# A change to a kernel

A Trainium2 kernel in raw Bass. Each change is traced through the code before it is run; then its result is given, and at the end why.

## The inputs

The reference program's inputs, by name, type and shape:

~~~text
x: float32 [8, 128, 128]
ctx_1024: float32 [8, 128, 128]
L0_attn_in_proj_w: float32 [512, 128]
L0_attn_conv_w: float32 [256, 1, 4]
L0_attn_conv_bias: float32 [256]
L0_attn_x_proj_w: float32 [40, 256]
L0_attn_dt_proj_w: float32 [256, 8]
L0_attn_dt_proj_bias: float32 [256]
L0_attn_A_log: float32 [256, 16]
L0_attn_D_skip: float32 [256]
L0_attn_convb_w: float32 [256, 1, 4]
L0_attn_convb_bias: float32 [256]
L0_attn_x_proj_b_w: float32 [40, 256]
L0_attn_dt_proj_b_w: float32 [256, 8]
L0_attn_dt_proj_b_bias: float32 [256]
L0_attn_A_b_log: float32 [256, 16]
L0_attn_D_b_skip: float32 [256]
L0_attn_out_proj_w: float32 [128, 256]
L0_xattn_Wq: float32 [128, 128]
L0_xattn_Wk: float32 [128, 128]
L0_xattn_Wv: float32 [128, 128]
L0_xattn_Wo: float32 [128, 128]
L0_ffn_gate_w: float32 [128, 8]
L0_ffn_w1: float32 [8, 128, 512]
L0_ffn_w2: float32 [8, 512, 128]
~~~

## The kernel

This version passes the check below. Parts that the changes do not touch are left out, as marked.

~~~python
from contextlib import ExitStack
import concourse.bass as bass
from concourse import mybir
F32 = mybir.dt.float32
BF16 = mybir.dt.bfloat16
U32 = mybir.dt.uint32
ALU = mybir.AluOpType
ACT = mybir.ActivationFunctionType
AX = mybir.AxisListType
P = 128
BANK = 512
EPS = 1e-5
def decoder_layer_kernel(nc, x, ctx_1024, in_proj_w, conv_w, conv_bias, x_proj_w, dt_proj_w, dt_proj_bias,
                         A_log, D_skip, convb_w, convb_bias, x_proj_b_w, dt_proj_b_w, dt_proj_b_bias,
                         A_b_log, D_b_skip, out_proj_w, Wq, Wk, Wv, Wo, gate_w, w1, w2, out):
    B, S, D = x.shape
    T = B * S
    TH = T // 2
    HB = B // 2
    DI = in_proj_w.shape[0] // 2
# ... lines 21 to 31 left out
    RING = 4
    STEPS = 2 * N
    DA_BANKS, HT_BANK, Y_BANK = 3, 3, 5
    HEADS = 16
# ... lines 36 to 43 stand in the diff
    CAP = 160
    EXTRA = CAP - P
    PER_B = P // EXTRA
    SLOTS = E * CAP
    ST = SLOTS // P
    ROW = D + 2
    SCALE = float(DH) ** -0.5
    assert S == P and D == P and TH == BANK and NH == 2 and CH * S == 2 * BANK
    d_slots = nc.dram_tensor("dispatched_tokens", (SLOTS, ROW), F32).ap()
    out_rows = out.rearrange("b s d -> (b s) d")
    d_b = nc.dram_tensor("b_rows", (2, N, T), F32).ap()
    with ExitStack() as ctx:
        def sb(name, shape, dt=F32):
            return ctx.enter_context(nc.sbuf_tensor(name, shape, dt))
        def sem(name):
            return ctx.enter_context(nc.semaphore(name))
        bank = ctx.enter_context(nc.psum_tensor("bank", [P, 8, BANK], F32))
        ident = sb("ident", [P, P])
# ... lines 62 to 76 left out
        gate = sb("gate", [P, E])
# ... lines 78 to 95 left out
        arena = sb("arena", [P, 12, T])
# ... lines 97 to 100 left out
        x1 = x_tok
        x2 = rows[:, :, :].rearrange("p a t -> p (a t)")[:, 0:B * ROW].rearrange("p (b d) -> p b d", d=ROW)
        b_bc = k_flat.rearrange("p (c t) -> p c t", t=T)
# ... lines 104 to 110 stand in the diff
        route_b = sb("route_b", [P, 8, B])
        zeros = sb("zeros", [P, ROW])
        tri = sb("tri", [P, P], BF16)
        ones = sb("ones", [P, P], BF16)
        route_mask_bf = sb("route_mask_bf", [P, B, E], BF16)
        rev_e = sb("rev_e", [P, B, E])
        slot_u = sb("slot_u", [P, B], U32)
# ... lines 118 to 123 stand in the diff
        u_pre = arena[:, 6:8, :]
        soft = [[(arena[:, 2 * h, :], arena[:, 2 * h + 1, :]) for h in range(NH)],
                [(arena[:, 10 + h, :], early[:, T * h:T * h + T]) for h in range(NH)]]
# ... lines 127 to 135 left out
        prob = [arena[:, c, :].rearrange("p (h k) -> p h k", h=CH) for c in range(3)]
        probT = [arena[:, 3 + c, :].rearrange("p (h k) -> p h k", h=CH) for c in range(2)]
        avT = [arena[:, 6, BANK * c:BANK * c + BANK] for c in range(2)]
# ... lines 139 to 145 stand in the diff
        hid = [arena[:, 4 + e, 0:FC * CAP].rearrange("p (c s) -> p c s", c=FC) for e in range(2)]
        y_tile = arena[:, 6:8, :].rearrange("p a t -> p (a t)")[:, 0:ST * D].rearrange("p (j d) -> p j d", d=D)
        res3 = arena[:, 10:12, :].rearrange("p a t -> p (a t)")[:, 0:ST * D].rearrange("p (j d) -> p j d", d=D)
# ... lines 149 to 153 left out
        x_in, win_in, small_in, wout_in = sem("x_in"), sem("win_in"), sem("small_in"), sem("wout_in")
        conv_w_in, small_gp_in = sem("conv_w_in"), sem("small_gp_in")
        ctx_in, attn_w_in, moe_w_in = sem("ctx_in"), sem("attn_w_in"), sem("moe_w_in")
        full = [sem(f"bank{i}_full") for i in range(8)]
        read = [sem(f"bank{i}_read") for i in range(8)]
        dve, act, pool = sem("dve_steps"), sem("act_steps"), sem("pool_steps")
        ident_ok, consts_ok, dtw_ok, pads_ok = sem("ident_ok"), sem("consts_ok"), sem("dtw_ok"), sem("pads_ok")
        wk_ok, diag_ok, head_mask_ok = sem("wk_ok"), sem("diag_ok"), sem("head_mask_ok")
        b_rows_out, a_exp, a_ok = sem("b_rows_out"), sem("a_exp"), sem("a_ok")
        xpad_ok, conv_ok, silu_ok = sem("xproj_pad_ok"), sem("conv_ok"), sem("silu_ok")
        one_rows_ok, abs_ok, exp_abs_ok = sem("one_rows_ok"), sem("abs_ok"), sem("exp_abs_ok")
        rest_ok, log_ok, delta_ok = sem("rest_ok"), sem("log_ok"), sem("delta_ok")
        du_ok, edge_ok = sem("du_ok"), sem("edge_ok")
        b_in = [sem(f"b_row_in{k}") for k in range(RING)]
        dA_ok, dBx_ok, scanned = sem("dA_ok"), sem("dBx_ok"), sem("scanned")
        turned, acc_ok, part_ok, added = sem("turned"), sem("acc_ok"), sem("y_part_ok"), sem("added")
        var_ok, rstd_ok, x1_ok, x2_ok = sem("var_ok"), sem("rstd_ok"), sem("x1_ok"), sem("x2_ok")
        exp_ok = sem("exp_ok")
        av_half = sem("av_half")
        v_zero = sem("v_zero")
        gate_d, gate_exp, route_mask = sem("gate_shifted"), sem("gate_exp"), sem("route_mask")
        slots_ok, zero_ok, dispatched = sem("slots_ok"), sem("zero_ok"), sem("dispatched")
        LOADS = ((E, ST), (0, 1), (1, 2), (2, 4), (4, E))
# ... lines 177 to 183 stand in the diff
        plan += [("u1_0", 4), ("u1_1", 5), ("z00", 6), ("z01", 7), ("z10", 0), ("z11", 1)]
        plan += [("x1_0", 2), ("x1_1", 3), ("c0", 0), ("d100", 5), ("d101", 6), ("d110", 7), ("d111", 4), ("c1", 1), ("skip", 3)]
        scan_from = len(plan)
# ... lines 187 to 208 stand in the diff
            plan += [(f"eoT{e - 1}", 5)] if 1 <= e <= E else []
            plan += [(f"eo{e - 2}", 6)] if e >= 2 else []
            plan += [(f"eo{E + (e - 2) // PER_B}", 7)] if e >= 2 and (e - 2) % PER_B == 0 else []
        where, before, holder, uses = {}, {}, [None] * 8, [0] * 8
# ... lines 213 to 221 left out
        def wait_read(eng, name):
            i, n = where[name]
            eng.wait_ge(read[i], n + 1)
        def to_fill(pe, name):
            for old in before[name]:
                wait_read(pe, old)
            return bank[:, where[name][0], :]
        def filled(name, last):
            last.then_inc(full[where[name][0]], 1)
        def to_read(eng, name):
            i, n = where[name]
            eng.wait_ge(full[i], n + 1)
            return bank[:, i, :]
# ... lines 235 to 241 stand in the diff
            return slice(HB * g, HB * g + HB)
        def tiles(ap, n):
            return ap.rearrange("p (a c) -> p a c", a=n)
# ... lines 245 to 258 left out
        def _(sp):
            sp.dma_start(x_tok[:, :, :], x.rearrange("b s d -> s b d")).then_inc(x_in, 16)
            sp.dma_start(win, in_proj_w.rearrange("(c p) d -> p c d", p=P)).then_inc(win_in, 16)
# ... lines 262 to 264 left out
            for dr in range(2):
# ... lines 266 to 269 left out
                sp.dma_start(xproj[:, dr, :], xp).then_inc(small_in, 16)
            sp.dma_start(wout, out_proj_w).then_inc(wout_in, 16)
            for n, w in enumerate((Wq, Wk, Wv, Wo)):
                sp.dma_start(wqkvo[:, n, :], w).then_inc(attn_w_in, 16)
            sp.dma_start(ctx_tok[:, :, :], ctx_1024.rearrange("b s d -> s b d")).then_inc(ctx_in, 16)
            sp.dma_start(gate[:, :], gate_w).then_inc(moe_w_in, 16)
            sp.dma_start(w1_sb[:, :, :], w1.rearrange("e d f -> d e f")).then_inc(moe_w_in, 16)
            sp.dma_start(w2_sb[:, :, :, :], w2.rearrange("e (c p) d -> p e c d", p=P)).then_inc(moe_w_in, 16)
            sp.wait_ge(consts_ok, 1)
            sp.dma_start(d_slots.rearrange("(j p) d -> p j d", p=P),
                         zeros[:, :].unsqueeze(1).to_broadcast([P, ST, ROW])).then_inc(zero_ok, 16)
            for g in range(STEPS):
                dr, n = g // N, g % N
                if g in (0, RING):
                    now = g // RING
                    for th in range(2):
                        wait_read(sp, f"x{now}_{th}")
                    sp.dma_start(d_b[now], rows[B0:B0 + N, now, :]).then_inc(b_rows_out, 16)
                if n == 0:
                    sp.wait_ge(b_rows_out, 16 * (dr + 1))
                if g >= RING:
                    sp.wait_ge(dBx_ok, NH * (g - RING) + NH)
                sp.dma_start(b_bc[:, g % RING, :], d_b[dr, n:n + 1, :].to_broadcast([P, T])).then_inc(b_in[g % RING], 16)
            sp.wait_ge(dispatched, 16 * B)
            d_xe = d_slots.rearrange("(j p) d -> p j d", p=P)
            for k, (first, last) in enumerate(LOADS):
                sp.dma_start(xe[:, first:last, :], d_xe[:, first:last, :]).then_inc(xe_in[k], 16)
            sp.wait_ge(alone_ok, B)
            sp.dma_start(out.rearrange("b s d -> s b d"), y_alone).then_inc(alone_out, 16)
            sp.wait_ge(alone_out, 16)
            sp.wait_ge(stored, 16 * ST)
        @block.gpsimd
        def _(gp):
            steps = [0]
            def link(ins):
                steps[0] += 1
                ins.then_inc(pool, 1)
                gp.wait_ge(pool, steps[0])
# ... lines 308 to 318 left out
            gp.memset(xT[:, :, PAD + S:SP], 0.0).then_inc(pads_ok, 1)
            link(gp.memset(dtw[:, :, :, :], 0.0))
            gp.memset(xi[:, :, 0:PAD], 0.0).then_inc(pads_ok, 1)
            gp.memset(xi[:, :, PAD + S:SP], 0.0).then_inc(pads_ok, 1)
            gp.memset(xprojT[:, :, :, :], 0.0).then_inc(xpad_ok, 1)
            gp.wait_ge(small_gp_in, 16 * 6)
            for j in range(2 * NH):
                last = gp.tensor_copy(dtw[:, :, :, QUAD * j:QUAD * j + R + 1], dt_in[:, :, :, :])
# ... lines 327 to 332 stand in the diff
                             pattern=[[1, P]], channel_multiplier=-1).then_inc(consts_ok, 1)
            gp.iota(rev_e[:, :, :], pattern=[[0, B], [-1, E]], base=E, channel_multiplier=0,
# ... lines 335 to 340 left out
            def add_log_1(h):
# ... lines 342 to 344 left out
                gp.tensor_tensor(delta[:, 1, h, :], delta[:, 1, h, :], soft[1][h][1], ALU.add).then_inc(delta_ok, 1)
            def weigh_u1(h):
                gp.wait_ge(delta_ok, NH + h + 1)
                gp.tensor_tensor(du[:, 1, h, :], delta[:, 1, h, :], uT[:, 1, h, :], ALU.mult).then_inc(du_ok, 1)
            def dbx_step(g, dr):
# ... lines 350 to 353 left out
                for h in range(NH):
# ... lines 355 to 357 left out
                    gp.tensor_tensor(dBx[g % 2][h], du[:, dr, h, :], b_bc[:, g % RING, :], ALU.mult).then_inc(dBx_ok, 1)
# ... lines 359 to 364 left out
            def rstd_of(norm, g, first, last):
                gp.wait_ge(var_ok, B * norm + last)
                link(gp.tensor_scalar(rstd[:, first:last], moments[:, first:last, 1], EPS, None, ALU.add))
                gp.tensor_tensor(rstd[:, first:last], rstd[:, first:last], neg_half[:, first:last],
                                 ALU.pow).then_inc(rstd_ok, 1)
            gp.wait_ge(dA_ok, 4 * STEPS)
            gp.memset(v_pad[:, :, :, DH + 1:32], 0.0).then_inc(v_zero, 1)
            gp.memset(v_pad[:, :, :, DH:DH + 1], 1.0).then_inc(v_zero, 1)
            for g in range(2):
# ... lines 374 to 406 stand in the diff
                was_read(name, sc.activation(dst, rearranged(to_read(sc, name)), func, **how))
            evacuate("xT1", xT[:, group(1), PAD:PAD + S], lambda ap: tiles(ap, HB))
# ... lines 409 to 413 left out
            sc.activation(a_neg[:, :, :, :], a_log[:, :, :, :], ACT.Exp).then_inc(a_exp, 1)
# ... lines 415 to 420 left out
            def silu_second(dr, th):
                sc.wait_ge(conv_ok, 2 * dr + th + 1)
                sc.activation(uT[:, dr, 1, half(th)], u_pre[:, dr, half(th)], ACT.Silu,
                              bias=col(dr, 1)).then_inc(silu_ok, 1)
            def copy_rows(dr, th):
                src = to_read(sc, f"x{dr}_{th}")
# ... lines 427 to 429 left out
            def exp_abs(dr, h):
                e, _ = soft[dr][h]
                for th in range(2):
                    sc.activation(e[:, half(th)], to_read(sc, f"d{dr}{h}{th}"), ACT.Abs).then_inc(abs_ok, 1)
# ... lines 434 to 488 left out
            def weigh(g, b):
# ... lines 490 to 493 left out
                at = DI * (b % 2)
                sc.activation(y_part[:, p, at:at + DI], hT(g, b), ACT.Copy,
                              scale=c_col[:, dr, b, n:n + 1]).then_inc(part_ok, 1)
# ... lines 497 to 521 left out
            for g in range(2):
                sc.wait_ge(head_mask_ok, 1)
                src = tiles(to_read(sc, f"k{g}"), HB)
                for j in range(GH):
                    last = sc.activation(k_maskT[:, group(g), j, :], src, ACT.Copy, scale=head_mask[:, j:j + 1])
# ... lines 527 to 568 stand in the diff
                evacuate(f"xeT{e}", xeT[e % 2], lambda ap: ap[:, 0:CAP])
            copy_xe(0)
            for e in range(E):
# ... lines 572 to 574 left out
                if e >= 2:
                    to_read(sc, f"eoT{e - 2}")
# ... lines 577 to 582 stand in the diff
                return pe.transpose(dst, src, ident[0:src.shape[0], 0:src.shape[0]])
            def turn_group(name, sources):
# ... lines 585 to 588 left out
            def keep_busy(k, times):
                for _ in range(times):
                    turn(bank[:, k, 0:P], ident[:, :])
# ... lines 592 to 708 left out
            for g in range(STEPS):
# ... lines 710 to 718 left out
                if 2 <= g < 2 + 4 * PAIRS and g % 2 == 0:
                    at = g // 2 - 1
# ... lines 721 to 750 left out
            def turn_x1(g):
                pe.wait_ge(x1_ok, HB * (g + 1))
# ... lines 753 to 757 left out
            for g in range(2):
# ... lines 759 to 762 left out
                for b in range(HB):
                    t0 = TH * g + S * b
# ... lines 765 to 770 stand in the diff
                wait_read(pe, f"k{b // HB}")
                wait_read(pe, f"q{b // HB}")
# ... lines 773 to 777 left out
            def turn_probs(i):
                pe.wait_ge(exp_ok, i + 1)
                to_fill(pe, f"pT{i}")
                for h in range(CH):
                    last = turn(bank[:, 4 + h // 4, S * (h % 4):S * (h % 4) + S], prob[i % 3][:, h, :])
                filled(f"pT{i}", last)
            def weigh_values(i):
                b, c = i // 2, i % 2
                wait_read(pe, f"v{b // HB}")
                wait_read(pe, f"pT{i}")
                dst = bank[:, where[f"av{b}"][0], :] if c else to_fill(pe, f"av{b}")
                for h in range(CH * c, CH * c + CH):
                    g, j = h // GH, h % GH
                    last = pe.matmul(dst[32 * j:32 * j + 32, S * g:S * g + S], v_pad[:, b, h, :],
                                     probT[c][:, h % CH, :], start=True, stop=True)
                if not c:
                    last.then_inc(av_half, 1)
                else:
                    filled(f"av{b}", last)
            def turn_values(b):
                wait_read(pe, f"av{b}")
                dst = to_fill(pe, f"avq{b}")
                for g in range(HEADS // GH):
                    last = turn(dst[:, S * g:S * g + S], avT[b % 2][:, S * g:S * g + S])
                filled(f"avq{b}", last)
            def turn_out(b):
                wait_read(pe, f"avq{b}")
                dst = to_fill(pe, f"oT{b}")
                filled(f"oT{b}", turn(dst[:, 0:S], o_tok[b % 2]))
            def project_out(b):
# ... lines 808 to 826 stand in the diff
                first, last_b = ROUTES[g]
                many = last_b - first
                pe.wait_ge(consts_ok, 5)
                pe.wait_ge(route_mask, g + 1)
                dst = to_fill(pe, f"count{g}")
                masks = route_mask_bf[:, :, :].rearrange("p b e -> p (b e)")
                pe.matmul(dst[:, 0:many * E], tri[:, :], masks[:, E * first:E * last_b], start=True, stop=False,
                          skip_group_check=True)
                for ago in range(1, last_b):
                    skipped = max(ago - first, 0)
                    last = pe.matmul(dst[:, E * skipped:E * many], ones[:, :],
                                     masks[:, E * (first + skipped - ago):E * (last_b - ago)],
                                     start=False, stop=(ago == last_b - 1), skip_group_check=True)
                filled(f"count{g}", last)
            pe.wait_ge(v_zero, 2)
            turn_x1(0)
            queries(0)
            turn_x1(1)
# ... lines 845 to 866 stand in the diff
                pe.wait_ge(xe_in[[k for k, (first, last) in enumerate(LOADS) if first <= e < last][0]], 16)
                dst = to_fill(pe, f"xeT{e}")
# ... lines 869 to 872 left out
            for e in range(E + 2):
                if e < E:
                    wait_read(pe, f"xeT{e}")
                    to_fill(pe, f"h{e}")
                    for c in range(FC):
                        at = (BANK // 2) * (c % 2)
# ... lines 879 to 891 left out
                if e >= 2:
                    done, k = e - 2, E + (e - 2) // PER_B
                    at = EXTRA * (done % PER_B)
# ... lines 895 to 902 left out
        def _(ve):
            steps = [0]
            def link(ins):
                steps[0] += 1
                ins.then_inc(dve, 1)
                ve.wait_ge(dve, steps[0])
            def evacuate(name, dst, rearranged=lambda ap: ap):
                was_read(name, ve.tensor_copy(dst, rearranged(to_read(ve, name))))
# ... lines 911 to 917 left out
            def conv(dr, th):
                pre = tiles(u_pre[:, dr, half(th)], HB)
                wait_read(ve, f"xi{th}")
                for k in range(K):
                    off = k if dr == 0 else 2 * PAD - k
                    src, tap = xi[:, group(th), off:off + S], cw[:, dr, 1, k:k + 1]
# ... lines 924 to 932 left out
            src = to_read(ve, "xproj")
# ... lines 934 to 954 left out
            def add_rest(dr, h):
# ... lines 956 to 960 left out
                for th in range(2):
                    ve.wait_ge(abs_ok, 2 * NH * dr + 2 * h + th + 1)
                    src = to_read(ve, f"d{dr}{h}{th}")
# ... lines 964 to 1024 left out
            for th in range(2):
                for h in range(NH):
                    wait_read(ve, f"z{h}{th}")
                    src = to_read(ve, f"yT{h}{th}")
                    was_read(f"yT{h}{th}", ve.tensor_tensor(yzT[:, h, half(th)], src, szT[:, h, half(th)], ALU.mult))
            def moments_of(res, b):
# ... lines 1031 to 1037 stand in the diff
            for g in range(2):
                src = tiles(to_read(ve, f"o{g}"), HB)
                was_read(f"o{g}", ve.tensor_tensor(res1[:, group(g), :], src, x_tok[:, group(g), :], ALU.add))
# ... lines 1041 to 1047 left out
            def add_residual(b):
                src = to_read(ve, f"wo{b}")
                was_read(f"wo{b}", ve.tensor_tensor(res2[:, b, :], src[:, 0:D], x1[:, b, :], ALU.add))
            def shift_scores(i):
                c = i % 2
                to_read(ve, f"s{i}")
                src = bank[:, 2 * c:2 * c + 2, :].rearrange("p a (j k) -> p (a j) k", j=GH)
                if i >= 3:
                    to_read(ve, f"pT{i - 3}")
                if i >= 2:
                    wait_read(ve, f"s{i - 2}")
                steps[0] += 1
                ve.tensor_reduce(rmax[:, c, :], src, AX.X, ALU.max).then_inc(dve, 1)
                max_done = steps[0]
                if i % 2 == 1 and i >= 7:
                    add_residual(i // 2 - 3)
                ve.wait_ge(dve, max_done)
                was_read(f"s{i}", ve.tensor_tensor(prob[i % 3], src, rmax[:, c, :].unsqueeze(2).to_broadcast([P, CH, S]),
# ... lines 1066 to 1071 stand in the diff
                was_read(f"avq{b}", ve.tensor_tensor(o_tok[b % 2].rearrange("p (h e) -> p h e", h=HEADS),
                                                     by_head[:, :, 0:DH],
                                                     inv_sum[:, :].unsqueeze(2).to_broadcast([P, HEADS, DH]), ALU.mult))
            def over_e(ap, many):
                return ap.unsqueeze(2).to_broadcast([P, many, E])
            def choose_expert(g):
                bs = slice(*ROUTES[g])
                many = bs.stop - bs.start
                top, chosen = (route_b[:, k, bs] for k in (0, 1))
# ... lines 1081 to 1093 stand in the diff
                chosen, total, shift, place, over, slot = (route_b[:, k, bs] for k in range(1, 7))
                e_exp, scratch = route[:, 1, bs, :], route[:, 2, bs, :]
                link(ve.tensor_scalar(shift, chosen, float(EXTRA - P), float(P - EXTRA * E), ALU.mult, ALU.add))
                ve.wait_ge(gate_exp, g + 1)
                link(ve.tensor_reduce(total, e_exp, AX.X, ALU.add))
                ve.reciprocal(x2[:, bs, D], total).then_inc(slots_ok, 1)
                ve.wait_ge(route_mask, g + 1)
                counts = tiles(to_read(ve, f"count{g}")[:, 0:many * E], many)
                was_read(f"count{g}", ve.tensor_tensor(scratch, counts, route_mask_bf[:, bs, :], ALU.mult))
                wait_read(ve, f"count{g}")
                link(ve.tensor_reduce(place, scratch, AX.X, ALU.add))
                ve.scalar_tensor_tensor(slot, chosen, -float(EXTRA), place, ALU.mult, ALU.add)
                ve.tensor_scalar(over, place, float(CAP), float(4 * SLOTS), ALU.is_gt, ALU.mult)
# ... lines 1107 to 1166 stand in the diff
        "L0_attn_A_b_log", "L0_attn_D_b_skip", "L0_attn_out_proj_w", "L0_xattn_Wq", "L0_xattn_Wk", "L0_xattn_Wv",
        "L0_xattn_Wo", "L0_ffn_gate_w", "L0_ffn_w1", "L0_ffn_w2"]
def kernel(**inputs):
# ... lines 1170 to 1184 left out
~~~

## The check

Each version is built for the chip and then run in the instruction-level simulator with its race detector on. The run must end, and the outputs must be finite and agree with the reference within bounds. A version can fail by a data race, a semaphore race, a deadlock, NaN or inf, wrong values, a read of memory that it has not written, or a refusal by the build. The simulator fills memory that was never written with NaN and refuses most reads of bytes that still belong to an earlier tile.

## Change 1, to the kernel above

~~~diff
--- before.py
+++ after.py
@@ -36,8 +36,7 @@
     DH = D // HEADS
     GH = 4
     CH = 8
-    LAST = 2 * B + 6
-    ROUTES = ((0, B - 2), (B - 2, B))
+    ROUTES = ((0, B // 2), (B // 2, B))
     E = gate_w.shape[1]
     F = w1.shape[2]
     FC = F // P
@@ -104,7 +103,11 @@
         stats = sb("stats", [P, B, 6])
         moments = sb("moments", [P, B, 2])
         rstd = sb("rstd", [P, B])
-        neg_half = sb("neg_half", [P, ST])
+        neg_half = sb("neg_half", [P, B])
+        eps = sb("eps", [P, 1])
+        std = sb("std", [P, B])
+        centre = sb("centre", [P, P])
+        gate_c = sb("gate_centred", [P, E])
         rmax = sb("rmax", [P, 2, CH])
         inv_sum = sb("inv_sum", [P, HEADS])
         route = sb("route", [P, 3, B, E])
@@ -118,6 +121,7 @@
         token_u = sb("token_u", [P, ST], U32)
         tile_stats = sb("tile_stats", [P, ST, 6])
         tile_moments = sb("tile_moments", [P, ST, 2])
+        tile_std = sb("tile_std", [P, ST])
         tile_rstd = sb("tile_rstd", [P, ST])
         wk = arena[:, 8, :].rearrange("p (a k d) -> p a k d", a=2, k=K)
         xi = arena[:, 4:6, :].rearrange("p a t -> p (a t)")[:, 0:B * SP].rearrange("p (b s) -> p b s", b=B)
@@ -139,7 +143,7 @@
         o_tok = [arena[:, 7, S * c:S * c + S] for c in range(2)]
         oT = [arena[:, 7, S * c:S * c + S] for c in range(2, 4)]
         res2 = arena[:, 8, :].rearrange("p (b d) -> p b d", b=B)
-        x2T = arena[:, 9, :]
+        rawT = arena[:, 9, :]
         xe = arena[:, 0:2, :].rearrange("p a t -> p (a t)")[:, 0:ST * ROW].rearrange("p (j d) -> p j d", d=ROW)
         xeT = [arena[:, 2, CAP * k:CAP * k + CAP] for k in range(2)]
         eoT = [arena[:, 9, CAP * k:CAP * k + CAP] for k in range(2)]
@@ -177,7 +181,8 @@
         xe_in = [sem(f"xe_in{k}") for k in range(len(LOADS))]
         alone_ok, alone_out, stored = sem("alone_ok"), sem("alone_out"), sem("stored")
         token_ok, tile_var_ok = sem("token_ok"), sem("tile_var_ok")
-        tile_rstd_ok, tile_ok = sem("tile_rstd_ok"), sem("tile_ok")
+        tile_std_ok, tile_ok = sem("tile_std_ok"), sem("tile_ok")
+        centre_ok, std_ok = sem("centre_ok"), sem("std_ok")
         plan = [("xT0", 0), ("xT1", 1), ("winT", 2), ("wkT0", 3), ("xi0", 5), ("xi1", 6), ("xproj", 7), ("dtw", 2)]
         plan += [("u0_0", 0), ("wkT1", 4), ("u0_1", 1), ("x0_0", 5), ("x0_1", 6), ("qkv", 3), ("woutT", 4)]
         plan += [(f"d0{h}{th}", 2 * h + th) for h in range(NH) for th in range(2)]
@@ -187,22 +192,24 @@
         plan += [(f"y{p}", Y_BANK + p) for p in range(PAIRS)]
         plan += [(f"yT{h}{th}", 2 * th + h) for th in range(2) for h in range(NH)]
         plan += [("ctxT0", 6), ("ctxT1", 7)]
-        plan += [("o0", 4), ("o1", 5), ("k0", 0), ("v0", 1), ("k1", 2), ("v1", 3)]
+        plan += [("o0", 4), ("o1", 5), ("k0", 0), ("v0", 1), ("k1", 2), ("v1", 3), ("centred", 5)]
         plan += [("x1T0", 6), ("q0", 4), ("x1T1", 7), ("s0", 0, 2), ("q1", 7), ("s1", 2, 2)]
-        for i in range(LAST):
+        for i in range(2 * B):
             if 1 <= i < 2 * B - 1:
                 plan += [(f"s{i + 1}", 2 * ((i + 1) % 2), 2)]
-            if i % 2 == 1 and 5 <= i < 2 * B + 5:
+            if i % 2 == 1 and i >= 5:
                 plan += [(f"avq{i // 2 - 2}", 7)]
-            if i % 2 == 0 and 6 <= i < 2 * B + 6:
+            if i % 2 == 0 and i >= 6:
                 plan += [(f"oT{i // 2 - 3}", 7)]
-            if 1 <= i < 2 * B + 1:
+            if i >= 1:
                 plan += [(f"pT{i - 1}", 4, 2)]
-            if i % 2 == 0 and 2 <= i < 2 * B + 2:
+            if i % 2 == 0 and i >= 2:
                 plan += [(f"av{i // 2 - 1}", 6)]
-            if i % 2 == 0 and 6 <= i < 2 * B + 6:
+            if i % 2 == 0 and i >= 6:
                 plan += [(f"wo{i // 2 - 3}", 7)]
-        plan += [("x2T0", 0, 2), ("logits0", 2), ("count0", 2), ("x2T1", 3), ("logits1", 0), ("count1", 1), ("xeT0", 0)]
+        plan += [("raw0", 0), ("logits0", 1), (f"oT{B - 3}", 7), (f"pT{2 * B - 1}", 4, 2), (f"av{B - 1}", 6), ("count0", 2)]
+        plan += [(f"avq{B - 2}", 3), (f"avq{B - 1}", 0), (f"wo{B - 3}", 7), (f"oT{B - 2}", 1), (f"oT{B - 1}", 2)]
+        plan += [(f"wo{B - 2}", 3), (f"wo{B - 1}", 4), ("raw1", 5), ("logits1", 1), ("count1", 2), ("xeT0", 0)]
         for e in range(E + 2):
             plan += [(f"h{e}", 1 + 2 * (e % 2), 2)] if e < E else []
             plan += [(f"xeT{e + 1}", 0)] if e < E - 1 else []
@@ -235,7 +242,7 @@
         def was_read(name, last):
             last.then_inc(read[where[name][0]], 1)
         TILES = [(h, q) for q in range(2) for h in range(NH)]
-        FINISH = ((0, 1), (2, 3, E), (4, 5), (6,), (7, E + 1))
+        DONE = [j for e in range(E) for j in ((e, E + e // PER_B) if e % PER_B == PER_B - 1 else (e,))]
         def half(th):
             return slice(TH * th, TH * th + TH)
         def group(g):
@@ -327,6 +334,8 @@
             last.then_inc(dtw_ok, 1)
             gp.memset(zeros[:, :], 0.0).then_inc(consts_ok, 1)
             gp.memset(neg_half[:, :], -0.5).then_inc(consts_ok, 1)
+            gp.memset(eps[:, :], EPS).then_inc(centre_ok, 1)
+            gp.tensor_scalar(centre[:, :], ident[:, :], -1.0 / D, None, ALU.add).then_inc(centre_ok, 1)
             gp.memset(ones[:, :], 1.0).then_inc(consts_ok, 1)
             link(gp.memset(tri[:, :], 1.0))
             gp.affine_select(out=tri[:, :], in_=tri[:, :], compare_op=ALU.is_ge, fill=0.0, base=0,
@@ -374,33 +383,26 @@
                 rstd_of(0, g, HB * g, HB * g + HB)
             gp.iota(x2[:, :, D + 1:ROW], pattern=[[-S, B], [0, 1]], base=T, channel_multiplier=-1,
                     allow_small_or_imprecise_dtypes=True).then_inc(token_ok, 1)
-            for g, (first, last) in enumerate(ROUTES):
-                rstd_of(1, g, first, last)
+            rstd_of(1, 0, *ROUTES[0])
             gp.wait_ge(zero_ok, 16)
             gp.wait_ge(token_ok, 1)
             for g, (first, last) in enumerate(ROUTES):
                 gp.wait_ge(slots_ok, 2 * (g + 1))
                 for b in range(first, last):
+                    if b == 2:
+                        rstd_of(1, 1, *ROUTES[1])
+                    gp.wait_ge(x2_ok, b + 1)
                     gp.indirect_dma_start(d_slots, bass.IndirectOffsetOnAxis(slot_u[:, b:b + 1], 0), x2[:, b, :], None,
                                           bounds_check=SLOTS - 1, oob_is_err=False).then_inc(dispatched, 16)
-            rstd_of(2, 0, 0, B)
             for k in range(len(LOADS)):
                 gp.wait_ge(xe_in[k], 16)
             gp.tensor_scalar(token_u[:, :], xe[:, :, D + 1], -1.0, float(T), ALU.mult, ALU.add).then_inc(token_ok, 1)
             gp.wait_ge(token_ok, 2)
             gp.wait_ge(alone_out, 16)
-            done = 0
-            for tiles_now in FINISH:
-                done += len(tiles_now)
-                gp.wait_ge(tile_var_ok, done)
-                first, last = done - len(tiles_now), done
-                link(gp.tensor_scalar(tile_rstd[:, first:last], tile_moments[:, first:last, 1], EPS, None, ALU.add))
-                gp.tensor_tensor(tile_rstd[:, first:last], tile_rstd[:, first:last], neg_half[:, first:last],
-                                 ALU.pow).then_inc(tile_rstd_ok, 1)
-                for at, j in enumerate(tiles_now):
-                    gp.wait_ge(tile_ok, first + at + 1)
-                    gp.indirect_dma_start(out_rows, bass.IndirectOffsetOnAxis(token_u[:, j:j + 1], 0), y_tile[:, first + at, :],
-                                          None, bounds_check=T - 1, oob_is_err=False).then_inc(stored, 16)
+            for n, j in enumerate(DONE):
+                gp.wait_ge(tile_ok, n + 1)
+                gp.indirect_dma_start(out_rows, bass.IndirectOffsetOnAxis(token_u[:, j:j + 1], 0), y_tile[:, j, :],
+                                      None, bounds_check=T - 1, oob_is_err=False).then_inc(stored, 16)
         @block.scalar
         def _(sc):
             def evacuate(name, dst, rearranged=lambda ap: ap, func=ACT.Copy, **how):
@@ -527,42 +529,54 @@
                 was_read(f"k{g}", last)
                 evacuate(f"v{g}", v_pad[:, group(g), :, 0:DH].rearrange("p b h e -> p (b h) e"),
                          lambda ap: tiles(ap, HB * HEADS))
+            evacuate("centred", gate_c[:, :], lambda ap: ap[:, 0:E])
             evacuate("q0", qT[:, half(0)])
             evacuate("x1T1", x1T[:, half(1)])
             def route_exp(g):
                 bs = slice(*ROUTES[g])
                 sc.wait_ge(gate_d, g + 1)
                 sc.activation(route[:, 1, bs, :], route[:, 0, bs, :], ACT.Exp).then_inc(gate_exp, 1)
-            for i in range(LAST):
-                if 1 <= i < 2 * B + 1:
-                    c = i - 1
-                    to_read(sc, f"pT{c}")
-                    if c >= 2:
-                        if c % 2:
-                            to_read(sc, f"av{c // 2 - 1}")
-                        else:
-                            sc.wait_ge(av_half, c // 2)
-                    was_read(f"pT{c}", sc.activation(probT[c % 2].rearrange("p h k -> p (h k)"),
-                                                     bank[:, 4:6, :].rearrange("p a t -> p (a t)"), ACT.Copy))
-                if i < 2 * B:
-                    wait_read(sc, f"s{i}")
-                    sc.activation(prob[i % 3], prob[i % 3], ACT.Exp, scale=SCALE).then_inc(exp_ok, 1)
-                if i % 2 == 1 and 3 <= i < 2 * B + 3:
-                    b = i // 2 - 1
-                    if b >= 2:
-                        to_read(sc, f"avq{b - 2}")
-                    evacuate(f"av{b}", avT[b % 2])
-                if i % 2 == 1 and 5 <= i < 2 * B + 5:
-                    b = i // 2 - 2
-                    if b >= 2:
-                        to_read(sc, f"wo{b - 2}")
-                    evacuate(f"oT{b}", oT[b % 2], lambda ap: ap[:, 0:S])
-            to_read(sc, "x2T0")
-            was_read("x2T0", sc.activation(x2T[:, 0:S * ROUTES[0][1]],
-                                           bank[:, 0:2, :].rearrange("p a t -> p (a t)")[:, 0:S * ROUTES[0][1]], ACT.Copy))
+            def copy_probs(c):
+                to_read(sc, f"pT{c}")
+                if c >= 2:
+                    if c % 2:
+                        to_read(sc, f"av{c // 2 - 1}")
+                    else:
+                        sc.wait_ge(av_half, c // 2)
+                was_read(f"pT{c}", sc.activation(probT[c % 2].rearrange("p h k -> p (h k)"),
+                                                 bank[:, 4:6, :].rearrange("p a t -> p (a t)"), ACT.Copy))
+            def copy_values(b):
+                if b >= 2:
+                    to_read(sc, f"avq{b - 2}")
+                evacuate(f"av{b}", avT[b % 2])
+            def copy_out(b):
+                if b >= 2:
+                    to_read(sc, f"wo{b - 2}")
+                evacuate(f"oT{b}", oT[b % 2], lambda ap: ap[:, 0:S])
+            for i in range(2 * B):
+                if i >= 1:
+                    copy_probs(i - 1)
+                wait_read(sc, f"s{i}")
+                sc.activation(prob[i % 3], prob[i % 3], ACT.Exp, scale=SCALE).then_inc(exp_ok, 1)
+                if i % 2 == 1 and i >= 3:
+                    copy_values(i // 2 - 1)
+                if i % 2 == 1 and i >= 5:
+                    copy_out(i // 2 - 2)
+            copy_probs(2 * B - 1)
             route_exp(0)
-            evacuate("x2T1", x2T[:, S * ROUTES[1][0]:T], lambda ap: ap[:, 0:T - S * ROUTES[1][0]])
+            copy_values(B - 1)
+            copy_out(B - 2)
+            copy_out(B - 1)
+            evacuate("raw1", rawT[:, half(1)])
             route_exp(1)
+            sc.preload_act_table(ACT.Sqrt)
+            sc.wait_ge(centre_ok, 1)
+            sc.wait_ge(var_ok, 3 * B)
+            sc.activation(std[:, :], moments[:, :, 1], ACT.Sqrt, bias=eps[:, :]).then_inc(std_ok, 1)
+            def root_of_tile(n):
+                j = DONE[n]
+                sc.wait_ge(tile_var_ok, n + 1)
+                sc.activation(tile_std[:, j:j + 1], tile_moments[:, j, 1:2], ACT.Sqrt, bias=eps[:, :]).then_inc(tile_std_ok, 1)
             def copy_xe(e):
                 if e >= 2:
                     to_read(sc, f"h{e - 2}")
@@ -577,6 +591,12 @@
                 i = where[f"h{e}"][0]
                 was_read(f"h{e}", sc.activation(
                     hid[e % 2], bank[:, i:i + 2, :].rearrange("p a (c s) -> p (a c) s", c=2)[:, :, 0:CAP], ACT.Relu))
+                for n in range(len(DONE)):
+                    if DONE[n] < E and DONE[n] == e - 2 or DONE[n] >= E and DONE[n - 1] == e - 2:
+                        root_of_tile(n)
+            for n in range(len(DONE)):
+                if DONE[n] in (E - 2, E - 1, ST - 1):
+                    root_of_tile(n)
         @block.tensor
         def _(pe):
             def turn(dst, src):
@@ -765,6 +785,9 @@
                     last = pe.matmul(dst[:, D * b:D * b + D], ctxT[:, t0:t0 + S], qkvoT[:, 2, :],
                                      start=True, stop=True)
                 filled(f"v{g}", last)
+            pe.wait_ge(centre_ok, 2)
+            pe.wait_ge(moe_w_in, 48)
+            filled("centred", pe.matmul(to_fill(pe, "centred")[:, 0:E], centre[:, :], gate[:, :], start=True, stop=True))
             def scores(i):
                 b, c = i // 2, i % 2
                 to_fill(pe, f"s{i}")
@@ -808,19 +831,20 @@
                 wait_read(pe, f"oT{b}")
                 dst = to_fill(pe, f"wo{b}")
                 filled(f"wo{b}", pe.matmul(dst[:, 0:D], oT[b % 2], qkvoT[:, 3, :], start=True, stop=True))
+            def turn_residuals(g):
+                first, last_b = ROUTES[g]
+                dst = to_fill(pe, f"raw{g}")
+                for b in range(first, last_b):
+                    wait_read(pe, f"wo{b}")
+                    last = turn(dst[:, S * (b - first):S * (b - first) + S], res2[:, b, :])
+                filled(f"raw{g}", last)
             def gate_logits(g):
                 first, last_b = ROUTES[g]
-                pe.wait_ge(x2_ok, last_b)
-                to_fill(pe, f"x2T{g}")
-                flat = bank[:, where[f"x2T{g}"][0]:where[f"x2T{g}"][0] + 2, :].rearrange("p a t -> p (a t)")
+                dst = to_fill(pe, f"logits{g}")
+                wait_read(pe, "centred")
+                wait_read(pe, f"raw{g}")
                 for b in range(first, last_b):
-                    last = turn(flat[:, S * (b - first):S * (b - first) + S], x2[:, b, 0:D])
-                filled(f"x2T{g}", last)
-                pe.wait_ge(moe_w_in, 48)
-                dst = to_fill(pe, f"logits{g}")
-                wait_read(pe, f"x2T{g}")
-                for b in range(first, last_b):
-                    last = pe.matmul(dst[:, E * (b - first):E * (b - first) + E], x2T[:, S * b:S * b + S], gate[:, :],
+                    last = pe.matmul(dst[:, E * (b - first):E * (b - first) + E], rawT[:, S * b:S * b + S], gate_c[:, :],
                                      start=True, stop=True)
                 filled(f"logits{g}", last)
             def count_tokens(g):
@@ -845,22 +869,46 @@
             scores(0)
             queries(1)
             scores(1)
-            for i in range(LAST):
+            for i in range(2 * B):
                 if 1 <= i < 2 * B - 1:
                     scores(i + 1)
-                if i % 2 == 0 and 6 <= i < 2 * B + 6:
+                if i % 2 == 0 and i >= 6:
                     turn_out(i // 2 - 3)
-                if 1 <= i < 2 * B + 1:
+                if i >= 1:
                     turn_probs(i - 1)
-                if i % 2 == 1 and 5 <= i < 2 * B + 5:
+                if i == 2 * B - 1:
+                    turn_residuals(0)
+                if i % 2 == 1 and i >= 5:
                     turn_values(i // 2 - 2)
-                if 2 <= i < 2 * B + 2:
+                if i >= 2:
                     weigh_values(i - 2)
-                if i % 2 == 0 and 6 <= i < 2 * B + 6:
+                if i % 2 == 0 and i >= 6:
                     project_out(i // 2 - 3)
-            for g in range(len(ROUTES)):
-                gate_logits(g)
-                count_tokens(g)
+            gate_logits(0)
+            turn_out(B - 3)
+            turn_probs(2 * B - 1)
+            weigh_values(2 * B - 2)
+            count_tokens(0)
+            weigh_values(2 * B - 1)
+            turn_values(B - 2)
+            turn_values(B - 1)
+            project_out(B - 3)
+            turn_out(B - 2)
+            turn_out(B - 1)
+            project_out(B - 2)
+            project_out(B - 1)
+            turn_residuals(1)
+            gate_logits(1)
+            count_tokens(1)
+            wait_read(pe, f"av{B - 1}")
+            idle_bank = where[f"av{B - 1}"][0]
+            keep_busy(idle_bank, 16)
+            pe.wait_ge(slots_ok, 4)
+            keep_busy(idle_bank, 16)
+            for b in range(HB, B):
+                pe.wait_ge(dispatched, 16 * (b + 1))
+                keep_busy(idle_bank, 11)
+            keep_busy(idle_bank, 9)
             def turn_xe(e):
                 at = EXTRA * (e % PER_B)
                 pe.wait_ge(xe_in[0], 16)
@@ -1031,7 +1079,8 @@
                 link(ve.bn_stats(stats[:, b, :], res[:, b, 0:D]))
                 ve.bn_aggr(moments[:, b, :], stats[:, b, :]).then_inc(var_ok, 1)
             def normalize(res, dst, norm, g, first, last, done):
-                ve.wait_ge(rstd_ok, 2 * norm + g + 1)
+                if norm < 2:
+                    ve.wait_ge(rstd_ok, 2 * norm + g + 1)
                 for b in range(first, last):
                     ve.tensor_scalar(dst[:, b, 0:D], res[:, b, 0:D], moments[:, b, 0:1], rstd[:, b:b + 1],
                                      ALU.subtract, ALU.mult).then_inc(done, 1)
@@ -1066,6 +1115,8 @@
                                                    ALU.subtract))
             def normalize_values(b):
                 by_head = to_read(ve, f"avq{b}").rearrange("p (h e) -> p h e", h=HEADS)
+                if b:
+                    wait_read(ve, f"avq{b - 1}")
                 link(ve.reciprocal(inv_sum[:, :], by_head[:, :, DH]))
                 if b >= 2:
                     to_read(ve, f"oT{b - 2}")
@@ -1081,13 +1132,18 @@
                 shifted, scratch = route[:, 0, bs, :], route[:, 2, bs, :]
                 logits = tiles(to_read(ve, f"logits{g}")[:, 0:many * E], many)
                 link(ve.tensor_reduce(top, logits, AX.X, ALU.max))
-                ve.tensor_tensor(shifted, logits, over_e(top, many), ALU.subtract).then_inc(gate_d, 1)
-                was_read(f"logits{g}", ve.tensor_tensor(scratch, logits, over_e(top, many), ALU.is_ge))
-                wait_read(ve, f"logits{g}")
+                steps[0] += 1
+                ve.tensor_tensor(scratch, logits, over_e(top, many), ALU.is_ge).then_inc(dve, 1)
+                at_top = steps[0]
+                was_read(f"logits{g}", ve.tensor_tensor(shifted, logits, over_e(top, many), ALU.subtract))
+                ve.wait_ge(dve, at_top)
                 link(ve.tensor_tensor(scratch, scratch, rev_e[:, bs, :], ALU.mult))
                 link(ve.tensor_reduce(chosen, scratch, AX.X, ALU.max))
                 ve.tensor_tensor(route_mask_bf[:, bs, :], rev_e[:, bs, :], over_e(chosen, many),
                                  ALU.is_equal).then_inc(route_mask, 1)
+                wait_read(ve, f"logits{g}")
+                ve.wait_ge(rstd_ok, 2 + g + 1)
+                ve.tensor_tensor(shifted, shifted, over_e(rstd[:, bs], many), ALU.mult).then_inc(gate_d, 1)
             def place_tokens(g):
                 bs = slice(*ROUTES[g])
                 many = bs.stop - bs.start
@@ -1107,60 +1163,70 @@
                 link(ve.scalar_tensor_tensor(shift, place, float(P), shift, ALU.is_le, ALU.mult))
                 link(ve.scalar_tensor_tensor(slot, slot, float(SLOTS - P - 1), shift, ALU.add, ALU.add))
                 ve.tensor_tensor(slot_u[:, bs], slot, over, ALU.add).then_inc(slots_ok, 1)
-            for i in range(LAST + 1):
-                if i < 2 * B:
-                    shift_scores(i)
-                elif i % 2 == 1 and i < 2 * B + 7:
-                    add_residual(i // 2 - 3)
+            def end_batch(b):
+                wait_read(ve, f"wo{b}")
+                moments_of(res2, b)
+            for i in range(2 * B):
+                shift_scores(i)
                 if i == 3:
                     evacuate("q1", qT[:, half(1)])
-                if i % 2 == 1 and 5 <= i < 2 * B + 5:
+                if i == 2 * B - 1:
+                    evacuate("raw0", rawT[:, half(0)])
+                if i % 2 == 1 and i >= 5:
                     normalize_values(i // 2 - 2)
-                if i % 2 == 0 and 8 <= i < 2 * B + 8:
-                    wait_read(ve, f"wo{i // 2 - 4}")
-                    moments_of(res2, i // 2 - 4)
-                if i == 2 * B + 3:
-                    normalize(res2, x2, 1, 0, *ROUTES[0], x2_ok)
+                if i % 2 == 0 and i >= 8:
+                    end_batch(i // 2 - 4)
+            end_batch(B - 4)
+            normalize(res2, x2, 1, 0, *ROUTES[0], x2_ok)
             choose_expert(0)
+            place_tokens(0)
+            normalize_values(B - 2)
+            normalize_values(B - 1)
+            add_residual(B - 3)
+            end_batch(B - 3)
+            add_residual(B - 2)
+            add_residual(B - 1)
+            end_batch(B - 2)
+            end_batch(B - 1)
+            choose_expert(1)
             normalize(res2, x2, 1, 1, *ROUTES[1], x2_ok)
-            place_tokens(0)
-            choose_expert(1)
             place_tokens(1)
             for b in range(B):
                 moments_of(x2, b)
+            ve.wait_ge(std_ok, 1)
+            link(ve.reciprocal(rstd[:, :], std[:, :]))
             normalize(x2, y_alone, 2, 0, 0, B, alone_ok)
-            order = [j for now in FINISH for j in now]
             def finish_tile(j):
                 src = to_read(ve, f"eo{j}")
                 for k in range(len(LOADS)):
                     ve.wait_ge(xe_in[k], 16)
-                at = order.index(j)
-                was_read(f"eo{j}", ve.scalar_tensor_tensor(res3[:, at, :], src[:, 0:D], xe[:, j, D:D + 1], xe[:, j, 0:D],
+                was_read(f"eo{j}", ve.scalar_tensor_tensor(res3[:, j, :], src[:, 0:D], xe[:, j, D:D + 1], xe[:, j, 0:D],
                                                            ALU.mult, ALU.add))
                 wait_read(ve, f"eo{j}")
-                link(ve.bn_stats(tile_stats[:, at, :], res3[:, at, :]))
-                ve.bn_aggr(tile_moments[:, at, :], tile_stats[:, at, :]).then_inc(tile_var_ok, 1)
-            def store_tiles(k):
-                first = sum(len(now) for now in FINISH[0:k])
-                ve.wait_ge(tile_rstd_ok, k + 1)
-                for at in range(first, first + len(FINISH[k])):
-                    ve.tensor_scalar(y_tile[:, at, :], res3[:, at, :], tile_moments[:, at, 0:1], tile_rstd[:, at:at + 1],
-                                     ALU.subtract, ALU.mult).then_inc(tile_ok, 1)
-            stores = 0
-            for e in range(E + 1):
-                if e < E:
-                    if e >= 2:
-                        to_read(ve, f"eo{e - 2}")
-                    evacuate(f"eoT{e}", eoT[e % 2], lambda ap: ap[:, 0:CAP])
-                if e >= 2 and stores < len(FINISH) and max(FINISH[stores][0:2]) <= e - 2:
-                    store_tiles(stores)
-                    stores += 1
+                link(ve.bn_stats(tile_stats[:, j, :], res3[:, j, :]))
+                ve.bn_aggr(tile_moments[:, j, :], tile_stats[:, j, :]).then_inc(tile_var_ok, 1)
+            def store_tile(j):
+                ve.wait_ge(tile_std_ok, DONE.index(j) + 1)
+                link(ve.reciprocal(tile_rstd[:, j:j + 1], tile_std[:, j:j + 1]))
+                ve.tensor_scalar(y_tile[:, j, :], res3[:, j, :], tile_moments[:, j, 0:1], tile_rstd[:, j:j + 1],
+                                 ALU.subtract, ALU.mult).then_inc(tile_ok, 1)
+            for e in range(E):
+                if e >= 2:
+                    to_read(ve, f"eo{e - 2}")
+                evacuate(f"eoT{e}", eoT[e % 2], lambda ap: ap[:, 0:CAP])
+                if e >= 2:
+                    store_tile(e - 2)
+                    if (e - 1) % PER_B == 0:
+                        store_tile(E + (e - 2) // PER_B)
                 if e >= 1:
                     finish_tile(e - 1)
                     if e % PER_B == 0:
                         finish_tile(E + (e - 1) // PER_B)
-            for k in range(stores, len(FINISH)):
-                store_tiles(k)
+            store_tile(E - 2)
+            finish_tile(E - 1)
+            finish_tile(ST - 1)
+            store_tile(E - 1)
+            store_tile(ST - 1)
 _INS = ["x", "ctx_1024", "L0_attn_in_proj_w", "L0_attn_conv_w", "L0_attn_conv_bias", "L0_attn_x_proj_w",
         "L0_attn_dt_proj_w", "L0_attn_dt_proj_bias", "L0_attn_A_log", "L0_attn_D_skip", "L0_attn_convb_w",
         "L0_attn_convb_bias", "L0_attn_x_proj_b_w", "L0_attn_dt_proj_b_w", "L0_attn_dt_proj_b_bias",
~~~

### Trace

1. Hunks in order.
 - ROUTES becomes two halves and LAST goes.
 - New SBUF: eps, std, centre, gate_c, tile_std.
 - x2T is renamed rawT (arena 9).
 - Semaphores tile_std_ok, centre_ok and std_ok are added; tile_rstd_ok goes.
 - Plan: "centred" on bank 5, and a new tail raw0..count1.
 - DONE replaces FINISH.
 - Pool: eps and centre are made; dispatch waits on x2_ok; rstd_of(1,1) moves inside dispatch; tile stores go one at a time.
 - ACT: the attention tail is unrolled; Sqrt gives std and tile_std.
 - PE: centred, turn_residuals and the tail, then keep_busy calls paced by `slots_ok` and `dispatched`.
 - DVE: choose_expert scales by rstd; new tail; store_tile.

2. Sizes. TH == BANK gives T = 1024, so with S = 128, B = 8, HB = 4 and ROUTES = (0,4),(4,8). CAP 160 gives EXTRA 32 and PER_B 4. LOADS and the old FINISH fit E = 8, ST = 10. DONE = 0,1,2,3,8,4,5,6,7,9. The new SBUF tiles add roughly 1.1 KiB per partition; growth is small.

3. Who writes eps, centre and gate_c first? Pool memsets eps (centre_ok 1), then writes centre (2). ACT Sqrt waits 1; PE waits 2 and moe_w_in 48, the total of three loads. Both centre_ok increments come from one engine in program order. The write of ident is in left-out lines; a linked Pool memset of dtw stands between it and this read. PE fills centred on bank 5 after o1 is read, ACT evacuates it, and gate_logits has `wait_read(pe, "centred")`. Closed on the printed lines.

4. PE tail against plan, bank by bank. Could a cycle form?
 - raw0 (bank 0) follows s14 and needs wo0..wo3 read. add_residual(3) runs in shift_scores(13), so they are met. DVE evacuates raw0 at i = 15, before normalize_values(5).
 - logits0 (bank 1) needs raw0 read. oT5 (bank 7) needs avq5 read. ACT's copy_out(5) precedes copy_probs(15), just as PE's turn_out(5) precedes turn_probs(15).
 - av7 (6) needs av6 read: copy_values(6) at i = 15 follows weigh_values(13). count0 (2) follows s15.
 - avq6 (3) follows s15, avq7 (0) follows raw0, wo5 (7) follows oT5, oT6 (1) follows logits0, oT7 (2) follows count0, wo6 (3) follows avq6, wo7 (4) and raw1 (5) follow pT15.
 DVE reads logits0 and count0 before normalize_values(6), and neither depends on avq6. ACT's route_exp(0) precedes copy_values(7), and gate_d needs only logits0 and rstd. No cycle.

5. rstd chain. var_ok reaches 8 in norm 0; rstd_of(1,0) waits 12, met by end_batch(3) at i = 14. rstd_ok becomes 3, which choose_expert(0) and normalize wait for. At b == 2 Pool waits var_ok 16, met by end_batch(7). DVE needs no dispatch to get there. rstd_ok 4 releases choose_expert(1). For norm 2, ACT waits var_ok 24, then std_ok, and DVE overwrites rstd after its own last readers. moments_of(x2, b) comes after place_tokens(1), whose links follow the normalize writes. Holds.

6. choose_expert. scratch increments dve and is waited as at_top before its product with rev_e. shifted increments read[logits], which is waited before the multiply by rstd; gate_d follows that multiply. ACT then reads the scaled values. This subtracts the maximum, then scales by a positive rstd, and centre takes the mean out of gate, so the logits keep their meaning. Closes.

7. Expert loop. finish_tile runs 0,1,2,3,8,4,5,6,7,9, which is DONE. root_of_tile at e = 2 takes tile 0 (tile_var_ok 1), at e = 5 tiles 3 and 8 (4, 5), at e = 7 tile 5 (7), then 6, 7, 9 (8 to 10). store_tile waits DONE.index(j)+1, and store order is the same: at e = 5, tiles 3 then 8. Pool's tile_ok n+1 matches. tile_std `[:, j:j+1]` and tile_moments `[:, j, 1:2]` are both [P,1].

8. Dispatch data. Before the DMA of batch b, Pool holds slots_ok 2 or 4, token_ok 1, zero_ok 16 and x2_ok b+1. Row columns 0..127 come from normalize, column 128 from the reciprocal, 129 from the iota. All are written.

9. keep_busy placement. Bank 6 is taken after `wait_read(pe, f"av{B - 1}")`. The next bank-6 tenant is eo0, also on PE. `slots_ok` 4 is the total from one engine. The memory side is ordered.

10. The new waits on `dispatched`. Pool issues eight DMAs, each `.then_inc(dispatched, 16)`, with no wait on dispatched between them. Before the change, the printed waiter is `sp.wait_ge(dispatched, 16 * B)`, that is 128, the sum of all. PE now has `pe.wait_ge(dispatched, 16 * (b + 1))` for b = 4..7: 80, 96, 112, 128. Question: does 80 name the first five DMAs?
 The Trainium skill's DMA page says each of up to 16 SDMA engines posts its own +1 as its share lands, that nothing orders DMAs across those engines, and that two DMAs in flight on one semaphore can let a threshold pass before the earlier one has landed.

11. Is something else ordering them? For b = 4..7 Pool waits `slots_ok` 4 once, then x2_ok 5..8; normalize(…ROUTES[1]…) precedes place_tokens(1) on DVE, so all four x2_ok values are reached before slots_ok 4. The last four DMAs go out back to back. When PE waits for 80, DMA 4 and DMAs 5 to 7 may all be in flight, and DMAs 0 to 3 have no completion wait either. So 80 can be met by 64 plus increments of any of 4..7; 96 and 112 likewise. Only 128 is unambiguous.
 The rest of the printed code avoids this: xe_in has one semaphore per load, b_in one per ring slot, and b_rows_out 16 is waited for before the second transfer is issued.

12. Does it matter that the waits only pace idle transposes? No data depends on 80, 96 or 112, so values stay right and nothing hangs. The check, however, counts a wait that different increments can meet as a failure in itself.

13. Weighing. Bank order, statistics, tile order and the reuse of arena 9 hold on the printed lines. The one fault is the three intermediate waits on `dispatched`, present on every schedule because nothing separates the DMAs. The forecast is a semaphore race there; the remaining doubt is whether the detector takes DMAs of one Pool queue as completing in order.

Verdict before the run: it fails with a semaphore race (chance of passing: 17 in 100).

### Result

The version failed with a semaphore race.

~~~text
SemaphoreRace: PE (I-3638) waits for semaphore $172 dispatched >= 80, which can be met by Pool (I-448) (incremented it to 16), Pool (I-452) (incremented it to 32), Pool (I-460) (incremented it to 48), Pool (I-464) (incremented it to 64), Pool (I-469) (incremented it to 80) and also by Pool (I-464) (incremented it to 64), Pool (I-469) (incremented it to 80), Pool (I-473) (incremented it to 96), Pool (I-477) (incremented it to 112), Pool (I-481) (incremented it to 128): on hardware the wait may pass after either.
~~~

## Trying a fix

Steps 10 and 11 found it: PE I-3638 waits for `dispatched` >= 80, which Pool I-448 to I-469, or a set with I-473 to I-481, can meet. One semaphore per dispatch also cures 96 and 112, and keeps the pacing; SP then waits for all eight.

~~~diff
--- before.py
+++ after.py
@@ -177,5 +177,6 @@
         v_zero = sem("v_zero")
         gate_d, gate_exp, route_mask = sem("gate_shifted"), sem("gate_exp"), sem("route_mask")
-        slots_ok, zero_ok, dispatched = sem("slots_ok"), sem("zero_ok"), sem("dispatched")
+        slots_ok, zero_ok = sem("slots_ok"), sem("zero_ok")
+        dispatched = [sem(f"dispatched{b}") for b in range(B)]
         LOADS = ((E, ST), (0, 1), (1, 2), (2, 4), (4, E))
         xe_in = [sem(f"xe_in{k}") for k in range(len(LOADS))]
@@ -298,5 +299,6 @@
                     sp.wait_ge(dBx_ok, NH * (g - RING) + NH)
                 sp.dma_start(b_bc[:, g % RING, :], d_b[dr, n:n + 1, :].to_broadcast([P, T])).then_inc(b_in[g % RING], 16)
-            sp.wait_ge(dispatched, 16 * B)
+            for b in range(B):
+                sp.wait_ge(dispatched[b], 16)
             d_xe = d_slots.rearrange("(j p) d -> p j d", p=P)
             for k, (first, last) in enumerate(LOADS):
@@ -394,5 +396,5 @@
                     gp.wait_ge(x2_ok, b + 1)
                     gp.indirect_dma_start(d_slots, bass.IndirectOffsetOnAxis(slot_u[:, b:b + 1], 0), x2[:, b, :], None,
-                                          bounds_check=SLOTS - 1, oob_is_err=False).then_inc(dispatched, 16)
+                                          bounds_check=SLOTS - 1, oob_is_err=False).then_inc(dispatched[b], 16)
             for k in range(len(LOADS)):
                 gp.wait_ge(xe_in[k], 16)
@@ -907,5 +909,5 @@
             keep_busy(idle_bank, 16)
             for b in range(HB, B):
-                pe.wait_ge(dispatched, 16 * (b + 1))
+                pe.wait_ge(dispatched[b], 16)
                 keep_busy(idle_bank, 11)
             keep_busy(idle_bank, 9)
~~~

Each of the eight semaphores receives one DMA's 16, so every wait for 16 names that DMA alone. SP still holds the `xe` loads until all eight dispatches have landed. Seven more semaphores are needed; `dispatched` had number 172, which likely leaves room under 256. Remaining risks are a use of `dispatched` in left-out lines and a second fault in the new tail. Steps 3 to 9 show none, so a pass is likely. Chance of passing: 85 in 100.

The patched version passed the check.

The run confirms that, for this check, a semaphore per dispatch removes the race, and that no second fault shows behind it; the patched version was not run on a chip. The patch cures the fault and keeps the pacing of `keep_busy(idle_bank, 11)`. It gives up no overlap, only seven more semaphores. PE waits on those of batches 4 to 7 alone, so batches 0 to 3 could share one, waited for at its full total.

## Why change 1 failed

The rule comes from the message and from the Trainium skill's page "DMA: Bandwidth & Descriptors": engines finish independently, so two DMAs in flight on one semaphore can fill each other's count. Before the change the only printed wait was SP's, for all of `16 * B`.

On a chip the wait may pass early, but it only paces `keep_busy(idle_bank, 11)`; SP still waited for the full total before loading `d_slots`. Wrong data is not expected (not run).

The trace in hindsight. The forecast was right, and by the real cause: steps 10 and 11 decided it. Step 11's claim that `slots_ok` 4 leaves the last four x2_ok waits already met fits the printed order of `normalize` before `place_tokens(1)`. Step 13's doubt, whether one Pool queue counts as completing in order, is settled for this check by the message. Steps 3 and 4 lean in part on left-out lines: the write of ident and the bodies of the bank bookkeeping. Step 2's E = 8 and ST = 10 also follow from what is printed: `L0_ffn_gate_w` is [128, 8], and `SLOTS // P` is 8 * 160 // 128 = 10. Step 2's figure of roughly 1.1 KiB is false: with E = 8 and ST = 10 the five new tiles take 4 + 32 + 512 + 32 + 40 = 620 bytes per partition, about 0.6 KiB, and the verdict does not rest on it.

To carry over. When a change adds a wait for part of a semaphore's total, look at each increment that the wait does not count. It is safe if it is ordered after the wait, or after the increments that the wait counts, as when the later DMA is issued only once the earlier ones are known to have landed. If it is ordered after neither, the wait names no definite transfers; wait for the full total or give the DMAs separate semaphores.
